# Overlapping the start of the output projection and second layer norm with the last attention step, with the attention-layout and output-bias buffers moved

A Trainium2 kernel in raw Bass, reviewed for correctness before it was run.

## The reference

~~~python
import numpy as np
import jax
import jax.numpy as jnp
def _softmax(x, axis=-1):
    return jax.nn.softmax(x, axis=axis)
def _gelu(x):
    return jax.nn.gelu(x, approximate=True)
def _silu(x):
    return jax.nn.silu(x)
def _sigmoid(x):
    return jax.nn.sigmoid(x)
def _layernorm(x, axis=-1, eps=1e-05):
    m = jnp.mean(x, axis=axis, keepdims=True)
    v = jnp.var(x, axis=axis, keepdims=True)
    return (x - m) / jnp.sqrt(v + eps)
def _scatter_add(tgt, idx, src, axis=0):
    return tgt.at[idx].add(src)
def _segment_sum(src, seg, n):
    return jax.ops.segment_sum(src, seg, n)
kernel_name = 'mk_lm_tower_d1_tok_ids1024_r4_1207b3'
def setup_inputs(seed: int=0):
    np.random.seed(seed)
    _w = jnp.asarray
    def _rec_inputs():
        import jax
        import jax.numpy as jnp
        _rk = jax.random.key(seed)
        x = jax.random.randint(jax.random.fold_in(_rk, 1), (2, 2048), 0, 50257, jnp.int32)
        return x
    x = _rec_inputs()
    def _L0_tok_setup():
        import jax, jax.numpy as jnp
        import numpy as np
        VOCAB, RANK, EMB = (50257, 64, 256)
        key = jax.random.key(seed)
        k1, k2, k3 = jax.random.split(key, 3)
        x = jax.random.randint(k1, (8, 1024), 0, VOCAB)
        A = jax.random.normal(k2, (VOCAB, RANK), dtype=jnp.float32) * 0.02
        B = jax.random.normal(k3, (RANK, EMB), dtype=jnp.float32) * 0.02
        return {'x': x, 'A': A, 'B': B}
    _L0_tok_all = _L0_tok_setup()
    _L0_tok_in = {k: v for k, v in _L0_tok_all.items() if k in ('A', 'B')}
    del _L0_tok_all
    def _L0_attn_setup():
        import jax, jax.numpy as jnp
        import numpy as np
        import math
        N, S, E, H = (4, 1024, 256, 16)
        D = E // H
        key = jax.random.key(seed)
        ks = jax.random.split(key, 9)
        w = 1.0 / math.sqrt(E)
        mk = lambda k, shape: jax.random.normal(k, shape, jnp.float32) * w
        return {'x': jax.random.normal(ks[0], (N, S, E), jnp.float32), 'Wq': mk(ks[1], (E, E)), 'bq': mk(ks[2], (E,)), 'Wk': mk(ks[3], (E, E)), 'bk': mk(ks[4], (E,)), 'Wv': mk(ks[5], (E, E)), 'bv': mk(ks[6], (E,)), 'Wo': mk(ks[7], (E, E)), 'bo': mk(ks[8], (E,))}
    _L0_attn_all = _L0_attn_setup()
    _L0_attn_in = {k: v for k, v in _L0_attn_all.items() if k in ('Wq', 'bq', 'Wk', 'bk', 'Wv', 'bv', 'Wo', 'bo')}
    del _L0_attn_all
    def _L0_ffn_setup():
        import jax, jax.numpy as jnp
        import numpy as np
        CAP_FACTOR = 1.5
        key = jax.random.key(seed)
        ks = jax.random.split(key, 6)
        E, S, D, M = (48, 4, 256, 256)
        K = D // S
        x = jax.random.normal(ks[0], (4, 1024, D), dtype=jnp.float32)
        Wr = jax.random.normal(ks[1], (E, D), dtype=jnp.float32) * 0.02
        W1 = jax.random.normal(ks[2], (E, S, D, M), dtype=jnp.float32) * (1.0 / np.sqrt(D))
        b1 = jnp.zeros((E, S, M), dtype=jnp.float32)
        W2 = jax.random.normal(ks[3], (E, S, M, K), dtype=jnp.float32) * (1.0 / np.sqrt(M))
        b2 = jnp.zeros((E, S, K), dtype=jnp.float32)
        return {'x': x, 'Wr': Wr, 'W1': W1, 'b1': b1, 'W2': W2, 'b2': b2}
    _L0_ffn_all = _L0_ffn_setup()
    _L0_ffn_in = {k: v for k, v in _L0_ffn_all.items() if k in ('Wr', 'W1', 'b1', 'W2', 'b2')}
    del _L0_ffn_all
    return {'x': x, 'L0_tok_A': _L0_tok_in['A'], 'L0_tok_B': _L0_tok_in['B'], 'L0_attn_Wq': _L0_attn_in['Wq'], 'L0_attn_bq': _L0_attn_in['bq'], 'L0_attn_Wk': _L0_attn_in['Wk'], 'L0_attn_bk': _L0_attn_in['bk'], 'L0_attn_Wv': _L0_attn_in['Wv'], 'L0_attn_bv': _L0_attn_in['bv'], 'L0_attn_Wo': _L0_attn_in['Wo'], 'L0_attn_bo': _L0_attn_in['bo'], 'L0_ffn_Wr': _L0_ffn_in['Wr'], 'L0_ffn_W1': _L0_ffn_in['W1'], 'L0_ffn_b1': _L0_ffn_in['b1'], 'L0_ffn_W2': _L0_ffn_in['W2'], 'L0_ffn_b2': _L0_ffn_in['b2']}
def reference(x, L0_tok_A, L0_tok_B, L0_attn_Wq, L0_attn_bq, L0_attn_Wk, L0_attn_bk, L0_attn_Wv, L0_attn_bv, L0_attn_Wo, L0_attn_bo, L0_ffn_Wr, L0_ffn_W1, L0_ffn_b1, L0_ffn_W2, L0_ffn_b2):
    import jax
    import jax.numpy as jnp
    def _L0_tok_ref(x, A, B):
        import jax, jax.numpy as jnp
        import numpy as np
        VOCAB, RANK, EMB = (50257, 64, 256)
        return jnp.einsum('bsr,re->bse', A[x], B)
    def _L0_attn_ref(x, Wq, bq, Wk, bk, Wv, bv, Wo, bo):
        import jax, jax.numpy as jnp
        import numpy as np
        import math
        N, S, E, H = (4, 1024, 256, 16)
        D = E // H
        n, s, e = x.shape
        h, d = (H, D)
        scale = 1.0 / math.sqrt(d)
        def proj(W, b):
            y = jnp.einsum('nse,fe->nsf', x, W) + b
            return y.reshape(n, s, h, d).transpose(0, 2, 1, 3)
        Q = proj(Wq, bq)
        K = proj(Wk, bk)
        V = proj(Wv, bv)
        scores = jnp.einsum('nqhd,nkhd->nhqk', Q, K) * scale
        attn = jax.nn.softmax(scores, axis=-1)
        out = jnp.einsum('nhql,nlhd->nqhd', attn, V)
        out = out.reshape(n, s, e)
        return jnp.einsum('nse,fe->nsf', out, Wo) + bo
    def _L0_ffn_ref(x, Wr, W1, b1, W2, b2):
        import jax, jax.numpy as jnp
        import numpy as np
        CAP_FACTOR = 1.5
        orig_shape = x.shape
        D = x.shape[-1]
        E = Wr.shape[0]
        xf = x.reshape(-1, D)
        T = xf.shape[0]
        cap = int(CAP_FACTOR * T / E)
        logits = xf @ Wr.T
        vals, idx = jax.lax.top_k(logits.T, cap)
        w = jax.nn.softmax(vals, axis=-1)
        xg = xf[idx]
        h = jax.nn.gelu(jnp.einsum('ecd,esdm->ecsm', xg, W1) + b1[:, None], approximate=False)
        y = jnp.einsum('ecsm,esmk->ecsk', h, W2) + b2[:, None]
        y = y.reshape(E, cap, D) * w[..., None]
        out = jnp.zeros_like(xf).at[idx.reshape(-1)].add(y.reshape(-1, D))
        return out.reshape(orig_shape)
    h = _L0_tok_ref(x, L0_tok_A, L0_tok_B)
    h = h + _L0_attn_ref(_layernorm(h, axis=-1), L0_attn_Wq, L0_attn_bq, L0_attn_Wk, L0_attn_bk, L0_attn_Wv, L0_attn_bv, L0_attn_Wo, L0_attn_bo)
    h = h + _L0_ffn_ref(_layernorm(h, axis=-1), L0_ffn_Wr, L0_ffn_W1, L0_ffn_b1, L0_ffn_W2, L0_ffn_b2)
    return h
_drawn_inputs = setup_inputs
def setup_inputs(seed=0):
    import zlib
    import numpy as np
    out = dict(_drawn_inputs(seed))
    spreads = {'L0_ffn_b1': (0.0, 2.0), 'L0_ffn_b2': (0.0, 0.8)}
    factors = {}
    for name, (base, spread) in spreads.items():
        noise = np.random.default_rng([zlib.crc32(name.encode()), seed]).standard_normal(out[name].shape)
        drawn = base * np.exp(spread * noise) if base else spread * noise
        out[name] = jnp.asarray(drawn.astype(out[name].dtype))
    for name, factor in factors.items():
        out[name] = (out[name] * factor).astype(out[name].dtype)
    return out
~~~

## The kernel before

This version passed the check below.

Parts that the change does not touch are left out, as marked.

~~~python
from contextlib import ExitStack
import concourse.bass as bass
from concourse import mybir
P = 128
F32 = mybir.dt.float32
BF16 = mybir.dt.bfloat16
I32 = mybir.dt.int32
U32 = mybir.dt.uint32
ALU = mybir.AluOpType
ACT = mybir.ActivationFunctionType
AX = mybir.AxisListType
LN_EPS = 1e-5
LOWEST = -3.0e38
def wait_from_first(eng, sem, count):
    if isinstance(count, int) and count <= 0:
        return
    eng.wait_ge(sem, count)
def tower_kernel(nc, ids, A, B, WqT, WkT, WvT, WoT, bqkv, bo, WrT, W1, b1T, W2, b2T, out):
    RANK, E = B.shape
    NX, _, EW = W1.shape
    T = ids.shape[0] * ids.shape[1]
    NB, S = 2, T // 2
    NT = T // P
    H, D = 16, E // 16
    NH2 = E // P
    CH = 512
    TC = CH // P
    NC = T // CH
    SUB = 4
    MID = EW // (NH2 * SUB)
    MH = MID // P
    KO = E // SUB
    CAP = int(1.5 * T / NX)
    SCALE = 1.0 / float(D) ** 0.5
    G = CH // 8
    assert CAP == P and NB * NX <= P and NC % 2 == 0 and G == 64 and 8 * D == P and H == D
    h_dram = nc.dram_tensor("h_dram", [T, E], F32).ap()
    qkv_dram = nc.dram_tensor("qkv_dram", [NC, 3, E, CH], F32).ap()
    xn_dram = nc.dram_tensor("xn_dram", [T, E], F32).ap()
    ctx = ExitStack()
    with ctx:
        def sb(name, shape, dt=F32):
            return ctx.enter_context(nc.sbuf_tensor(name, shape, dt))
        def sem(name):
            return ctx.enter_context(nc.semaphore(name))
# ... lines 46 to 48 left out
        WN = EW + SUB * MH * KO
        WS = 12
# ... lines 51 to 57 left out
        ids_sb = sb("ids_sb", [P, NT], I32)
        b_sb = sb("b_sb", [P, 2 * E])
        bqkv_sb = sb("bqkv_sb", [P, 3 * NH2])
        wo_sb = sb("wo_sb", [P, NH2, E])
        wr_sb = sb("wr_sb", [P, NH2, NX])
        bn6 = sb("bn6", [P, 2, 6])
        mean_var = sb("mean_var", [P, 2, 2, 2])
        std = sb("std", [P, 2, 2])
        rstd = sb("rstd", [P, 2])
        rows_sb = sb("rows_sb", [P, 2 * TC, RANK])
        def carve(base, at, n):
            return base[:, at:at + n], at + n
        at = 0
        wqkv_sb, at = carve(work, at, 3 * NH2 * E)
        wqkv_sb = wqkv_sb.rearrange("p (w h e) -> p w h e", w=3, h=NH2)
        xnT, at = carve(work, at, 2 * NH2 * CH)
        xnT = xnT.rearrange("p (k h t) -> p k h t", k=2, h=NH2)
        rowsT, at = carve(work, at, P)
        h_sb, at = carve(work, at, 2 * E)
        h_sb = h_sb.rearrange("p (k e) -> p k e", k=2)
        xn, at = carve(work, at, 2 * E)
        xn = xn.rearrange("p (k e) -> p k e", k=2)
        NR = G // 8 * 8
        prob = sb("prob", [P, 2, NR, H])
        prob_t = sb("prob_t", [P, G * H + 1])
        prob_t_at = (0, G * H // 2 + 1)
        row_max = sb("row_max", [P, 2, NR])
        row_sum = sb("row_sum", [P, 2, NR])
        qkv_sb, at = carve(work, at, 2 * CH)
        qkv_sb = qkv_sb.rearrange("p (k t) -> p k t", k=2)
        assert at <= 5760
        at = 0
        res_sb, at = carve(work, at, 4 * E)
        h2_sb, at = carve(work, at, 4 * E)
        xn2, at = carve(work, at, 4 * E)
        res_sb, h2_sb, xn2 = (v.rearrange("p (k n e) -> p k n e", k=2, n=2) for v in (res_sb, h2_sb, xn2))
        prob_f = prob[:, :, :, :].rearrange("p a g h -> p (a g h)")
        xn2T = prob_f[:, 4 * E:8 * E].rearrange("p (k h t) -> p k h t", k=2, h=NH2)
        bo_sb, _ = carve(rows_sb[:, :, :].rearrange("p k r -> p (k r)"), 0, E)
        att_sb = prob_f[:, 0:4 * E].rearrange("p (k h n r) -> p k h n r", k=2, h=NH2, n=2)
        logits, at = carve(work, at, S)
        LP = 64 + NX
        assert at <= 5760
        y_flat = y_t[:, :, :, :, :].rearrange("p w b h r -> p (w b h r)")
        at = 0
        top, at = carve(y_flat, at, CAP)
        top_at, at = carve(y_flat, at, CAP)
        top_atf, at = carve(y_flat, at, CAP)
        top_hi, at = carve(y_flat, at, CAP)
        top_hi = top_hi.bitcast(U32)
        top_hif, at = carve(y_flat, at, CAP)
        topT, at = carve(y_flat, at, P)
        topiT, at = carve(y_flat, at, P)
        b2_sb, at = carve(y_flat, at, NX * NH2)
        b1_sb, at = carve(y_flat, at, NX * SUB * MH)
        flip, at = carve(y_flat, at, P)
        first_row, at = carve(y_flat, at, P)
        other, at = carve(y_flat, at, P)
# ... lines 116 to 128 left out
        at = 0
        xg, at = carve(work, at, 4 * E)
        xg = xg.rearrange("p (k e) -> p k e", k=4)
        xgT, at = carve(work, at, 2 * E)
        xgT = xgT.rearrange("p (k e) -> p k e", k=2)
        act, at = carve(work, at, 2 * SUB * MH * P)
        act = act.rearrange("p (k s t) -> p k s t", k=2, t=P)
        yT_sb, at = carve(work, at, E)
        y_sb, at = carve(work, at, 4 * E)
        y_sb = y_sb.rearrange("p (k e) -> p k e", k=4)
        assert at <= 5760
        bank = [ctx.enter_context(nc.psum_tensor(f"bank{i}", [P, CH], F32)) for i in range(4)]
        att_ps = ctx.enter_context(nc.psum_tensor("att_ps", [P, 4, CH], F32))
# ... lines 142 to 199 left out
        FIRST = 80
# ... lines 201 to 219 left out
        e_yT = sem("e_yT")
        e_yT_sb = sem("e_yT_sb")
        e_y = sem("e_y")
        e_y_sb = sem("e_y_sb")
        e_out = sem("e_out")
        block = ctx.enter_context(nc.Block())
        h_rows = h_dram.rearrange("(c g u) e -> c g u e", g=G, u=8)
        def store_h(eng, c, j):
            eng.wait_ge(s_h_sb, 2 * c + j + 1)
            for v in range(2):
                eng.dma_start(h_rows[c, :, 4 * j + v:4 * j + 4:2, :], h_sb[G * v:G * v + G, :, :]).then_inc(
                    s_h_st0 if c == 0 else s_h_st, 16)
        def load_weights(eng, e, slot, done):
            eng.dma_start(slot[:, 0:EW], W1[bass.ds(e, 1), :, :].rearrange("a p n -> (a p) n")).then_inc(done, 16)
            eng.dma_start(slot[:, EW:WN], W2[bass.ds(e, 1), :, :].rearrange("a p n -> (a p) n")).then_inc(done, 16)
        def embed_chunks(eng, step):
            step(0, 0, True, False, False)
            step(1, 1, True, True, False)
            step(2, 0, True, True, False)
            step(2, 0, False, False, True)
            step(3, 1, True, True, True)
            with eng.Fori(2, NC // 2) as i:
                for u in range(2):
                    step(2 * i + u, u, True, True, True)
            step(NC, 0, False, True, True)
            step(NC + 1, 1, False, False, True)
        @block.sync
        def _(sp):
            sp.dma_start(ids_sb[:, :], ids).then_inc(s_ids, 16)
            sp.wait_ge(s_bzero, 1)
            for k in range(2):
                sp.dma_start(b_sb[k * RANK:(k + 1) * RANK, k * E:(k + 1) * E], B).then_inc(s_w, 16)
            for n, w in enumerate((WqT, WkT, WvT)):
                sp.dma_start(wqkv_sb[:, n, :, :], w.rearrange("(h p) e -> p h e", p=P)).then_inc(s_w, 16)
            sp.dma_start(bqkv_sb[:, :], bqkv).then_inc(s_w, 16)
            sp.dma_start(wo_sb[:, :, :], WoT.rearrange("(h p) e -> p h e", p=P)).then_inc(s_w, 16)
            sp.dma_start(wr_sb[:, :, :], WrT.rearrange("(h p) e -> p h e", p=P)).then_inc(s_w, 16)
            def operand_source(c, w, t):
                return qkv_dram[bass.ds(c, 1), w, :, G * t:G * t + G]
            def load_k(c, cp):
                sp.wait_ge(s_qkv_st[2], 16 * (c + 1))
                sp.wait_ge(s_qkv_st[3], 16 * (c + 1))
                for u in range(8):
                    if u == 7:
# ... lines 264 to 272 left out
            def load_v(c, cp):
                sp.wait_ge(s_qkv_st[4], 16 * (c + 1))
                sp.wait_ge(s_qkv_st[5], 16 * (c + 1))
                for u in range(8):
                    sp.dma_start(v_bd[cp][H * u:H * u + H, D * u:D * u + D, :],
                                 operand_source(c, 2, u).rearrange("c (h d) g -> (c h) d g", d=D)).then_inc(s_v[cp], 16)
            for j in range(2):
                store_h(sp, 0, j)
            def sp_step(c, cp, front, project, attend):
                if isinstance(c, int) and c == 1:
                    sp.wait_ge(s_zero, 3)
# ... lines 284 to 289 left out
            embed_chunks(sp, sp_step)
            sp.wait_ge(s_h, NT // 2)
            sp.dma_start(bo_sb[:, :], bo.to_broadcast([P, E])).then_inc(s_bo, 16)
            sp.wait_ge(s_qkv, 6 * NC)
            sp.wait_ge(s_h_st, 32 * (NT // 2 - 2))
            def load_res(p, k):
                wait_from_first(sp, t_res_b, p - 1)
                sp.dma_start(res_sb[:, k, :, :], h_dram[bass.ds(p * 2 * P, 2 * P), :].rearrange("(n p) e -> p n e", p=P)
                             ).then_inc(t_res[k], 16)
            def store_pair(p, k):
                sp.wait_ge(t_h2, p + 1)
                sp.dma_start(out[bass.ds(p * 2 * P, 2 * P), :].rearrange("(n p) e -> p n e", p=P), h2_sb[:, k, :, :]
                             ).then_inc(t_h2_st[k], 16)
                sp.wait_ge(t_xn, p + 1)
                sp.dma_start(xn_dram[bass.ds(p * 2 * P, 2 * P), :].rearrange("(n p) e -> p n e", p=P), xn2[:, k, :, :]
                             ).then_inc(t_xn_st[k], 16)
            load_res(0, 0)
            load_res(1, 1)
# ... lines 308 to 314 left out
            for k in range(2):
                store_pair(NT // 2 - 2 + k, k)
            sp.wait_ge(t_att, NT // 2)
            sp.dma_start(b1_sb[:, :], b1T).then_inc(s_b1, 16)
            sp.dma_start(b2_sb[:, :], b2T).then_inc(s_b2, 16)
# ... lines 320 to 329 left out
        def _(pool):
            pool.memset(ident[:, :], 0.0).then_inc(s_id, 1)
            pool.memset(eps[:, :], LN_EPS).then_inc(s_const, 1)
            pool.wait_ge(s_id, 1)
            pool.affine_select(out=ident[:, :], in_=ident[:, :], compare_op=ALU.not_equal, fill=1.0,
                               base=0, pattern=[[-1, P]], channel_multiplier=1).then_inc(s_const, 1)
            def gather(t):
                k = t % (2 * TC)
                if t >= 2 * TC:
                    pool.wait_ge(s_rowsT, (t - 2 * TC) // 2 + 1)
                pool.indirect_dma_start(out=rows_sb[:, k, :], out_offset=None, in_=A,
                                        in_offset=bass.IndirectOffsetOnAxis(ap=ids_sb[:, t:t + 1], axis=0)
# ... lines 342 to 347 left out
            def store_qkv(c, n):
                pool.wait_ge(s_qkv_sb, 6 * c + n + 1)
                pool.dma_start(qkv_dram[c, n // 2, (n % 2) * P:(n % 2) * P + P, :], qkv_sb[:, n % 2, :]
                               ).then_inc(s_qkv_st[n], 16)
            def store_and_gather(c, j):
                if 0 < c < NC:
# ... lines 354 to 363 left out
            for n in (4, 5):
                pool.wait_ge(s_qkv_st[n], 16 * NC)
            pool.wait_ge(s_h_st, 32 * (NT // 2 - 2))
            pool.wait_ge(s_xT_sb, NT // 2)
            pool.memset(logits[0:64, :], LOWEST).then_inc(c_fill, 1)
            def bias_pair(p, k):
                pool.wait_ge(t_res[k], 16 * ((p - k) // 2 + 1))
                if not (isinstance(p, int) and p < 2):
                    pool.wait_ge(t_xn, p - 1)
                    pool.wait_ge(t_h2_st[k], 16 * ((p - k) // 2))
                pool.tensor_tensor(h2_sb[:, k, :, :], res_sb[:, k, :, :], bo_sb[:, :].unsqueeze(1).to_broadcast([P, 2, E]),
                                   ALU.add).then_inc(t_res_b, 1)
            pool.wait_ge(s_bo, 16)
            for k in range(2):
                bias_pair(k, k)
            with pool.Fori(1, NT // 4) as i:
                for k in range(2):
                    bias_pair(2 * i + k, k)
            pool.wait_ge(t_att, NT // 2)
            pool.memset(flip[:, :], 0.0).then_inc(s_id, 1)
            pool.memset(first_row[:, :], 0.0).then_inc(s_id, 1)
# ... lines 385 to 397 left out
            for k in range(2):
                pool.wait_ge(t_xn_st[k], 16 * NT // 4)
                pool.wait_ge(t_h2_st[k], 16 * NT // 4)
            def fetch(e):
                if e >= 4:
# ... lines 403 to 406 left out
            def add_out(e):
# ... lines 408 to 410 left out
                pool.indirect_dma_start(out=out, out_offset=bass.IndirectOffsetOnAxis(ap=tok_idx[:, e:e + 1], axis=0),
                                        in_=y_sb[:, e % 4, :], in_offset=None, compute_op=ALU.add).then_inc(e_out, 16)
            for e in range(NX + 4):
                if e < NX:
# ... lines 415 to 418 left out
        def _(pe):
            pe.wait_ge(s_const, 2)
            pe.wait_ge(s_w, 16 * 8)
            def rows_transpose(c, cp, j):
# ... lines 423 to 426 left out
                pe.transpose(bank[0][:, 0:P], rows_sb[:, slot:slot + 2, :].rearrange("p k r -> p (k r)"),
                             ident[:, :]).then_inc(s_rowsT, 1)
            def embed(c, j):
                pe.wait_ge(s_rowsT_sb, 2 * c + j + 1)
                pe.matmul(bank[0][:, :], rowsT[:, :], b_sb[:, :], start=True, stop=True).then_inc(s_h, 1)
            def xn_transpose(c, j):
                pe.wait_ge(s_xn, 2 * c + j + 1)
# ... lines 434 to 439 left out
            def project(c, cp, n):
                if n == 0:
                    pe.wait_ge(s_xT_sb, 2 * c + 2)
                wait_from_first(pe, s_qkv_sb, 6 * c + n - 1)
                f = (n % 2) * P
                for h in range(NH2):
# ... lines 446 to 448 left out
            def block(half, b):
                return 2 * half + b // 4, slice((b % 4) * P, (b % 4 + 1) * P)
            def scores(c, cp, half):
                if half == 0:
# ... lines 453 to 462 left out
            def prob_transpose(c, half):
                pe.wait_ge(s_exp, 2 * c + half + 1)
                for b in range(8):
                    bk, cols = block(half, b)
                    last = pe.transpose(att_ps[:, bk, cols], prob_f[:, (8 * half + b) * P:(8 * half + b + 1) * P], ident[:, :])
                last.then_inc(s_pt, 1)
            def value_product(c, cp, half):
                if half == 0:
                    pe.wait_ge(s_v[cp], 16 * 8 * ((c - cp) // 2 + 1))
                pe.wait_ge(s_pt_sb, 2 * c + half + 1)
                for b in range(8):
                    bk, cols = block(half, b)
                    for q in range(4):
                        g = 32 * half + 4 * b + q
                        at = prob_t_at[half] + 32 * ((4 * b + q) // 2) + q % 2 - half
                        last = pe.matmul(att_ps[32 * q:32 * q + 32, bk, cols], prob_t[:, at:at + 32], v_bd[cp][:, :, g],
                                         start=True, stop=True)
                last.then_inc(s_pv, 1)
            def out_transpose(c, half):
                pe.wait_ge(s_o, 2 * c + half + 1)
                for b in range(8):
                    bk, cols = block(half, b)
                    last = pe.transpose(att_ps[:, bk, cols], prob_f[:, (8 * half + b) * P:(8 * half + b + 1) * P], ident[:, :])
                last.then_inc(s_ot, 1)
            def pe_step(c, cp, front, proj, attend):
                def proj_half(n):
                    if proj:
                        project(c - 1, 1 - cp, n)
                if front:
                    rows_transpose(c, cp, 0)
                proj_half(0)
                if front:
                    embed(c, 0)
                proj_half(1)
                if attend:
                    scores(c - 2, cp, 0)
                    scores(c - 2, cp, 1)
                if front:
                    rows_transpose(c, cp, 1)
                    xn_transpose(c, 0)
                proj_half(2)
                if front:
                    embed(c, 1)
                if attend:
                    prob_transpose(c - 2, 0)
                proj_half(3)
                if attend:
                    prob_transpose(c - 2, 1)
                    value_product(c - 2, cp, 0)
                proj_half(4)
                if attend:
                    value_product(c - 2, cp, 1)
                if front:
                    xn_transpose(c, 1)
                if attend:
                    out_transpose(c - 2, 0)
                proj_half(5)
                if attend:
                    out_transpose(c - 2, 1)
            embed_chunks(pe, pe_step)
            pe.wait_ge(s_y, 2 * NC)
            pe.wait_ge(s_qkv_sb, 6 * NC)
            def wo_product(p, k):
                pe.wait_ge(t_att, p + 1)
                wait_from_first(pe, t_h2, p - 1)
                for n in range(2):
                    for h in range(NH2):
                        last = pe.matmul(bank[2 + k][:, n * E:(n + 1) * E], att_sb[:, k, h, n, :], wo_sb[:, h, :],
                                         start=(h == 0), stop=(h == NH2 - 1))
                last.then_inc(t_o, 1)
            def xn2_transpose(p, k):
                pe.wait_ge(t_xn, p + 1)
                wait_from_first(pe, t_xT_sb, p - 1)
                for h in range(NH2):
                    for n in range(2):
                        last = pe.transpose(bank[k][:, (2 * h + n) * P:(2 * h + n + 1) * P],
                                            xn2[:, k, n, h * P:(h + 1) * P], ident[:, :])
                last.then_inc(t_xT, 1)
            def router(p, k):
                pe.wait_ge(t_xT_sb, p + 1)
                wait_from_first(pe, t_lg_sb, p - 1)
                for h in range(NH2):
                    last = pe.matmul(att_ps[64 * k:64 * k + NX, k, 0:2 * P], wr_sb[:, h, :], xn2T[:, k, h, :],
                                     start=(h == 0), stop=(h == NH2 - 1))
                last.then_inc(t_lg, 1)
            wo_product(0, 0)
            wo_product(1, 1)
            xn2_transpose(0, 0)
            wo_product(2, 0)
            xn2_transpose(1, 1)
            router(0, 0)
            wo_product(3, 1)
            with pe.Fori(1, NT // 4 - 1) as i:
                for k in range(2):
                    xn2_transpose(2 * i + k, k)
                    router(2 * i + k - 1, 1 - k)
                    wo_product(2 * i + k + 2, k)
            for k in range(2):
                xn2_transpose(NT // 2 - 2 + k, k)
                router(NT // 2 - 3 + k, 1 - k)
            router(NT // 2 - 1, 1)
            pe.wait_ge(t_lg_sb, NT // 2)
            pe.wait_ge(s_const, 6)
            pe.wait_ge(s_other, 2)
# ... lines 567 to 642 left out
        def _(sc):
            def h_copy(c, j):
# ... lines 645 to 648 left out
                else:
                    sc.wait_ge(s_h_st, 32 * (2 * c + j - 2))
                sc.activation(h_sb[:, :, :].rearrange("p k e -> p (k e)"), bank[0][:, :], ACT.Identity).then_inc(s_h_sb, 1)
            def root(c, j):
                sc.wait_ge(s_mv, 4 * c + 2 * j + 2)
                sc.activation(std[:, j, :], mean_var[:, j, :, 1], ACT.Sqrt, bias=eps[:, :]).then_inc(s_std, 1)
            def xT_copy(c, cp, j):
                sc.wait_ge(s_xT, 2 * c + j + 1)
                wait_from_first(sc, s_qkv, 6 * (c - 1))
                sc.activation(xnT[:, cp, :, j * 2 * P:(j + 1) * 2 * P], bank[1][:, :].rearrange("p (h t) -> p h t", h=NH2),
                              ACT.Identity).then_inc(s_xT_sb, 1)
            def bias_add(c, n):
                k = n % 2
                sc.wait_ge(s_qkv, 6 * c + n + 1)
                if n >= 2:
                    sc.wait_ge(s_qkv_st[n - 2], 16 * (c + 1))
                else:
                    wait_from_first(sc, s_qkv_st[n + 4], 16 * c)
                sc.activation(qkv_sb[:, k, :], bank[2 + k][:, :], ACT.Identity, bias=bqkv_sb[:, n:n + 1]).then_inc(s_qkv_sb, 1)
            def exponentials(c, half):
                sc.wait_ge(s_sub, 2 * c + half + 1)
                sc.activation(prob[:, half, :, :], prob[:, half, :, :], ACT.Exp, scale=SCALE).then_inc(s_exp, 1)
            def banks(half, pattern, **sizes):
                return att_ps[:, 2 * half:2 * half + 2, :].rearrange(pattern, **sizes)
            def prob_t_copy(c, half):
                sc.wait_ge(s_pt, 2 * c + half + 1)
                wait_from_first(sc, s_pv, 2 * (c - 1) + half + 1)
                at = prob_t_at[half]
                sc.activation(prob_t[:, at:at + G * H // 2].rearrange("p (r h w) -> p r w h", h=H, w=2),
                              banks(half, "p a (r w h x) -> p (a r) w h x", w=2, h=H, x=2)[:, :, :, :, half],
                              ACT.Identity).then_inc(s_pt_sb, 1)
            def y_out(c, batch, part, half):
                sc.wait_ge(s_ot, 2 * c + half + 1)
                row = y_t[:, :, bass.ds(batch, 1), :, bass.ds(part * 32 + 16 * half, 16)]
                sc.activation(row.rearrange("p w b h r -> p w (b h) r"),
                              banks(half, "p a (r w h x) -> p w h (a r) x", w=2, h=H, x=2)[:, :, :, :, half],
                              ACT.Identity).then_inc(s_y, 1)
            def act_step(c, cp, front, proj, attend):
                def bias_half(n):
                    if proj:
                        bias_add(c - 1, n)
                def y_half(half):
                    if attend:
                        y_out(c - 2, (c - 2) // (NC // NB), (c - 2) % (NC // NB), half)
                bias_half(0)
                if front:
                    h_copy(c, 0)
                bias_half(1)
                if front:
                    root(c, 0)
                if attend:
                    exponentials(c - 2, 0)
                if front:
                    xT_copy(c, cp, 0)
                bias_half(2)
                if front:
                    h_copy(c, 1)
                if attend:
                    exponentials(c - 2, 1)
                    prob_t_copy(c - 2, 0)
                if front:
                    root(c, 1)
                bias_half(3)
                if attend:
                    prob_t_copy(c - 2, 1)
                bias_half(4)
                if front:
                    xT_copy(c, cp, 1)
                y_half(0)
                bias_half(5)
                y_half(1)
            embed_chunks(sc, act_step)
            def root2(p, k):
                sc.wait_ge(t_mv, 2 * p + 2)
                sc.activation(std[:, k, :], mean_var[:, k, :, 1], ACT.Sqrt, bias=eps[:, :]).then_inc(t_std, 1)
            def xn2T_copy(p, k):
                sc.wait_ge(t_xT, p + 1)
                wait_from_first(sc, t_lg, p - 1)
                sc.activation(xn2T[:, k, :, :], bank[k][:, :].rearrange("p (h t) -> p h t", h=NH2), ACT.Identity
                              ).then_inc(t_xT_sb, 1)
            def logits_out(p, k, i):
                sc.wait_ge(t_lg, p + 1)
                sc.activation(logits[64 * k:64 * k + NX, bass.ds(i * 2 * P, 2 * P)], att_ps[64 * k:64 * k + NX, k, 0:2 * P],
                              ACT.Identity).then_inc(t_lg_sb, 1)
            def lay_pair(p, k):
                wait_from_first(sc, t_o, p - 1)
                HP = H // 2
                sc.activation(att_sb[:, k, :, :, :].rearrange("p h n r -> p h (n r)"),
                              y_t[:, :, bass.ds(p // HP, 1), bass.ds(2 * (p % HP), 2), :].rearrange("p h b n r -> p h (b n r)"),
                              ACT.Identity).then_inc(t_att, 1)
            sc.wait_ge(s_y, 2 * NC)
            lay_pair(0, 0)
            lay_pair(1, 1)
            sc.wait_ge(c_fill, 1)
            root2(0, 0)
            for k in range(2):
                lay_pair(k + 2, k)
                root2(k + 1, 1 - k)
                xn2T_copy(k, k)
            logits_out(0, 0, 0)
            with sc.Fori(1, NT // 4 - 1) as i:
                for k in range(2):
                    lay_pair(2 * i + k + 2, k)
                    root2(2 * i + k + 1, 1 - k)
                    xn2T_copy(2 * i + k, k)
                    logits_out(2 * i + k - 1, 1 - k, i - 1 + k)
            for k in range(2):
                p = NT // 2 - 2 + k
                if k == 0:
                    root2(p + 1, 1 - k)
                xn2T_copy(p, k)
                logits_out(p - 1, 1 - k, (p - 1) // 2)
# ... lines 761 to 766 left out
            def gelus(e, k):
                for half in range(2):
# ... lines 769 to 771 left out
                    for q in range(4):
                        n = 4 * half + q
                        last = sc.activation(act[:, k, n, :], h_bank[2 * k + half][:, q * P:(q + 1) * P], ACT.Gelu,
                                             bias=b1_sb[:, bass.ds(e * SUB * MH + n, 1)])
                    last.then_inc(e_act, 1)
            for e in range(2):
# ... lines 778 to 782 left out
        def _(dve):
            dve.memset(prob_t[:, G * H // 2:G * H // 2 + 1], 0.0).then_inc(s_zero, 1)
            dve.memset(b_sb[:, :], 0.0).then_inc(s_bzero, 1)
            dve.memset(k_bd[0][:, :, :], 0.0).then_inc(s_zero, 1)
            def rowsT_copy(c, j):
                dve.wait_ge(s_rowsT, 2 * c + j + 1)
                wait_from_first(dve, s_h, 2 * c + j)
                dve.tensor_copy(rowsT[:, :], bank[0][:, 0:P]).then_inc(s_rowsT_sb, 1)
            def stats(src, p, k, m_bn, m_mv):
                for n in range(2):
                    dve.bn_stats(bn6[:, n, :], src[:, n, :]).then_inc(m_bn, 1)
                dve.wait_ge(m_bn, 2 * p + 2)
                dve.memset(pad[:, 0:1], 0.0)
                for n in range(2):
                    dve.bn_aggr(mean_var[:, k, n, :], bn6[:, n, :]).then_inc(m_mv, 1)
            def norm(src, dst, p, k, m_std, m_rstd, m_out):
                wait_from_first(dve, m_out, p)
                dve.wait_ge(m_std, p + 1)
                dve.reciprocal(rstd[:, :], std[:, k, :]).then_inc(m_rstd, 1)
                dve.wait_ge(m_rstd, p + 1)
                for n in range(2):
                    last = dve.tensor_scalar(dst[:, n, :], src[:, n, :], mean_var[:, k, n, 0:1], rstd[:, n:n + 1],
                                             ALU.subtract, ALU.mult)
                last.then_inc(m_out, 1)
            def pair_stats(c, j):
                dve.wait_ge(s_h_sb, 2 * c + j + 1)
                stats(h_sb, 2 * c + j, j, s_bn, s_mv)
            def pair_norm(c, j):
                wait_from_first(dve, s_xT, 2 * c + j)
                norm(h_sb, xn, 2 * c + j, j, s_std, s_rstd, s_xn)
            def half_of_banks(half):
                return att_ps[:, 2 * half:2 * half + 2, :].rearrange("p a (x h) -> p (a x) h", h=H)
            def across(v, half):
                return v[:, half, :].unsqueeze(2).to_broadcast([P, NR, H])
            def less_max(c, half):
                n = 2 * c + half
                dve.wait_ge(s_sc, n + 1)
                dve.tensor_reduce(row_max[:, half, :], half_of_banks(half), axis=AX.X, op=ALU.max).then_inc(s_max, 1)
                dve.wait_ge(s_max, n + 1)
                wait_from_first(dve, s_ot, n - 1)
                dve.tensor_tensor(prob[:, half, :, :], half_of_banks(half), across(row_max, half),
                                  ALU.subtract).then_inc(s_sub, 1)
            def sums(c, half):
                n = 2 * c + half
                dve.wait_ge(s_exp, n + 1)
                dve.tensor_reduce(row_sum[:, half, :], prob[:, half, :, :], axis=AX.X, op=ALU.add).then_inc(s_sum, 1)
                dve.wait_ge(s_sum, n + 1)
                dve.reciprocal(row_sum[:, half, :], row_sum[:, half, :]).then_inc(s_rsum, 1)
            def over_sum(c, half):
                n = 2 * c + half
                dve.wait_ge(s_rsum, n + 1)
                dve.wait_ge(s_pv, n + 1)
                dve.tensor_tensor(prob[:, half, :, :], half_of_banks(half), across(row_sum, half), ALU.mult).then_inc(s_o, 1)
            def dve_step(c, cp, front, proj, attend):
                def zero_v(part):
                    if isinstance(c, int) and c == 1:
                        dve.memset(v_bd[1][:, part * 32:part * 32 + 32, :], 0.0).then_inc(s_zero1, 1)
                if front:
                    rowsT_copy(c, 0)
                    pair_stats(c, 0)
                    pair_norm(c, 0)
                zero_v(0)
                zero_v(1)
                if attend:
                    less_max(c - 2, 0)
                if front:
                    rowsT_copy(c, 1)
                if attend:
                    less_max(c - 2, 1)
                    sums(c - 2, 0)
                if front:
                    pair_stats(c, 1)
                if attend:
                    sums(c - 2, 1)
                if front:
                    pair_norm(c, 1)
                zero_v(2)
                zero_v(3)
                if attend:
                    over_sum(c - 2, 0)
                    over_sum(c - 2, 1)
            embed_chunks(dve, dve_step)
            def out_sum(p, k):
                dve.wait_ge(t_o, p + 1)
                dve.wait_ge(t_res_b, p + 1)
                dve.tensor_tensor(h2_sb[:, k, :, :], bank[2 + k][:, :].rearrange("p (n e) -> p n e", n=2),
                                  h2_sb[:, k, :, :], ALU.add).then_inc(t_h2, 1)
                dve.wait_ge(t_h2, p + 1)
                stats(h2_sb[:, k, :, :], p, k, t_bn, t_mv)
            def out_norm(p, k):
                if not (isinstance(p, int) and p < 2):
                    dve.wait_ge(t_xn_st[k], 16 * ((p - k) // 2))
                wait_from_first(dve, t_xT, p - 1)
                norm(h2_sb[:, k, :, :], xn2[:, k, :, :], p, k, t_std, t_rstd, t_xn)
            for k in range(2):
                out_sum(k, k)
                out_norm(k, k)
            with dve.Fori(1, NT // 4) as i:
                for k in range(2):
                    out_sum(2 * i + k, k)
                    out_norm(2 * i + k, k)
            dve.wait_ge(t_lg_sb, NT // 2)
            dve.wait_ge(t_att, NT // 2)
            steps = CAP // 8
            top_u = top_at[:, :].bitcast(U32)
            chain = [0]
            def link(ins):
                chain[0] += 1
                ins.then_inc(c_dve, 1)
                dve.wait_ge(c_dve, chain[0])
            c_max = ctx.enter_context(nc.semaphore("c_max"))
            c_pad = ctx.enter_context(nc.semaphore("c_pad"))
            c_rep = ctx.enter_context(nc.semaphore("c_rep"))
# ... lines 896 to 920 left out
            dve.tensor_copy(top_hif[0:LP, :], top_hi[0:LP, :]).then_inc(c_top, 1)
            dve.tensor_scalar(top_atf[64:LP, :], top_atf[64:LP, :], float(2 * P), None, ALU.add).then_inc(c_top, 1)
            dve.wait_ge(c_top, 4)
            dve.tensor_tensor(top_atf[0:LP, :], top_atf[0:LP, :], top_hif[0:LP, :], ALU.add).then_inc(c_top, 1)
            dve.wait_ge(c_T, 2)
            dve.tensor_copy(topT[:, 0:LP], bank[0][:, 0:LP]).then_inc(c_T_sb, 1)
# ... lines 927 to 936 left out
            link(dve.tensor_tensor(sel_if[:, :], sel_if[:, :], sel_mask[:, :], ALU.mult))
            dve.tensor_tensor(tok_idx[:, :], sel_if[:, :], rev_if[:, :], ALU.add).then_inc(c_done, 1)
            link(dve.tensor_tensor(sel_v[:, :], bank[2][:, 0:NX], topT[:, 0:NX], ALU.max))
            link(dve.tensor_copy(sel_max[:, :], bank[2][:, 128:128 + NX]))
# ... lines 941 to 950 left out
            def yT_copy(e, k):
                dve.wait_ge(e_yT, e + 1)
                wait_from_first(dve, e_y, e)
                for h in range(NH2):
                    dve.tensor_scalar(yT_sb[:, h * P:(h + 1) * P], bank[2 + k][:, h * P:(h + 1) * P],
                                      b2_sb[:, bass.ds(NH2 * e + h, 1)], None, ALU.add).then_inc(e_yT_sb, 1)
            def y_out(e, k, s):
                dve.wait_ge(e_y, e + 1)
# ... lines 959 to 981 left out
def kernel(x, L0_tok_A, L0_tok_B, L0_attn_Wq, L0_attn_bq, L0_attn_Wk, L0_attn_bk, L0_attn_Wv, L0_attn_bv,
# ... lines 983 to 986 left out
    P_ = 128
    c = np.ascontiguousarray
    x, A, B = np.asarray(x), np.asarray(L0_tok_A), np.asarray(L0_tok_B)
    E = B.shape[1]
    W1, W2 = np.asarray(L0_ffn_W1), np.asarray(L0_ffn_W2)
    NX, SUB, _, MID = W1.shape
    K = W2.shape[3]
# ... lines 994 to 1007 left out
    args = [nc.dram_tensor(n, a.shape, mybir.dt.from_np(a.dtype), kind="ExternalInput").ap() for n, a in arrays.items()]
    args.append(nc.dram_tensor("out", (x.size, E), F32, kind="ExternalOutput").ap())
# ... lines 1010 to 1013 left out
~~~

## The change

The change hides the start of the second phase behind the tail of attention. In the last pipeline step, Act lays out pairs 0 and 1 of batch 0, PE multiplies them by `Wo` while it would otherwise wait for the softmax, and DVE and Act run the residual sum and layer norm of pair 0 between the remaining attention operations. To free `prob` for attention, `att_sb` becomes two buffers: one in the dead `qkv_sb` part of `work`, and one over `rows_sb`. The output bias moves to `b_sb`, which is dead once the embedding is done.

~~~diff
--- before.py
+++ after.py
@@ -92,12 +92,14 @@
         xn2, at = carve(work, at, 4 * E)
         res_sb, h2_sb, xn2 = (v.rearrange("p (k n e) -> p k n e", k=2, n=2) for v in (res_sb, h2_sb, xn2))
         prob_f = prob[:, :, :, :].rearrange("p a g h -> p (a g h)")
         xn2T = prob_f[:, 4 * E:8 * E].rearrange("p (k h t) -> p k h t", k=2, h=NH2)
-        bo_sb, _ = carve(rows_sb[:, :, :].rearrange("p k r -> p (k r)"), 0, E)
-        att_sb = prob_f[:, 0:4 * E].rearrange("p (k h n r) -> p k h n r", k=2, h=NH2, n=2)
+        bo_sb, _ = carve(b_sb, 0, E)
         logits, at = carve(work, at, S)
         LP = 64 + NX
+        att0, at = carve(work, at, 2 * E)
+        att_sb = [v.rearrange("p (h n r) -> p h n r", h=NH2, n=2)
+                  for v in (att0, rows_sb[:, :, :].rearrange("p k r -> p (k r)"))]
         assert at <= 5760
         y_flat = y_t[:, :, :, :, :].rearrange("p w b h r -> p (w b h r)")
         at = 0
         top, at = carve(y_flat, at, CAP)
@@ -231,8 +233,10 @@
                     s_h_st0 if c == 0 else s_h_st, 16)
         def load_weights(eng, e, slot, done):
             eng.dma_start(slot[:, 0:EW], W1[bass.ds(e, 1), :, :].rearrange("a p n -> (a p) n")).then_inc(done, 16)
             eng.dma_start(slot[:, EW:WN], W2[bass.ds(e, 1), :, :].rearrange("a p n -> (a p) n")).then_inc(done, 16)
+        def is_last(c):
+            return isinstance(c, int) and c == NC + 1
         def embed_chunks(eng, step):
             step(0, 0, True, False, False)
             step(1, 1, True, True, False)
             step(2, 0, True, True, False)
@@ -483,54 +487,57 @@
                 for b in range(8):
                     bk, cols = block(half, b)
                     last = pe.transpose(att_ps[:, bk, cols], prob_f[:, (8 * half + b) * P:(8 * half + b + 1) * P], ident[:, :])
                 last.then_inc(s_ot, 1)
-            def pe_step(c, cp, front, proj, attend):
-                def proj_half(n):
-                    if proj:
-                        project(c - 1, 1 - cp, n)
-                if front:
-                    rows_transpose(c, cp, 0)
-                proj_half(0)
-                if front:
-                    embed(c, 0)
-                proj_half(1)
-                if attend:
-                    scores(c - 2, cp, 0)
-                    scores(c - 2, cp, 1)
-                if front:
-                    rows_transpose(c, cp, 1)
-                    xn_transpose(c, 0)
-                proj_half(2)
-                if front:
-                    embed(c, 1)
-                if attend:
-                    prob_transpose(c - 2, 0)
-                proj_half(3)
-                if attend:
-                    prob_transpose(c - 2, 1)
-                    value_product(c - 2, cp, 0)
-                proj_half(4)
-                if attend:
-                    value_product(c - 2, cp, 1)
-                if front:
-                    xn_transpose(c, 1)
-                if attend:
-                    out_transpose(c - 2, 0)
-                proj_half(5)
-                if attend:
-                    out_transpose(c - 2, 1)
-            embed_chunks(pe, pe_step)
-            pe.wait_ge(s_y, 2 * NC)
-            pe.wait_ge(s_qkv_sb, 6 * NC)
             def wo_product(p, k):
                 pe.wait_ge(t_att, p + 1)
                 wait_from_first(pe, t_h2, p - 1)
                 for n in range(2):
                     for h in range(NH2):
-                        last = pe.matmul(bank[2 + k][:, n * E:(n + 1) * E], att_sb[:, k, h, n, :], wo_sb[:, h, :],
+                        last = pe.matmul(bank[2 + k][:, n * E:(n + 1) * E], att_sb[k][:, h, n, :], wo_sb[:, h, :],
                                          start=(h == 0), stop=(h == NH2 - 1))
                 last.then_inc(t_o, 1)
+            def pe_step(c, cp, front, proj, attend):
+                def proj_half(n):
+                    if proj:
+                        project(c - 1, 1 - cp, n)
+                if front:
+                    rows_transpose(c, cp, 0)
+                proj_half(0)
+                if front:
+                    embed(c, 0)
+                proj_half(1)
+                if attend:
+                    scores(c - 2, cp, 0)
+                    scores(c - 2, cp, 1)
+                if is_last(c):
+                    pe.wait_ge(s_qkv_sb, 6 * NC)
+                    wo_product(0, 0)
+                    wo_product(1, 1)
+                if front:
+                    rows_transpose(c, cp, 1)
+                    xn_transpose(c, 0)
+                proj_half(2)
+                if front:
+                    embed(c, 1)
+                if attend:
+                    prob_transpose(c - 2, 0)
+                proj_half(3)
+                if attend:
+                    prob_transpose(c - 2, 1)
+                    value_product(c - 2, cp, 0)
+                proj_half(4)
+                if attend:
+                    value_product(c - 2, cp, 1)
+                if front:
+                    xn_transpose(c, 1)
+                if attend:
+                    out_transpose(c - 2, 0)
+                proj_half(5)
+                if attend:
+                    out_transpose(c - 2, 1)
+            embed_chunks(pe, pe_step)
+            pe.wait_ge(s_y, 2 * NC)
             def xn2_transpose(p, k):
                 pe.wait_ge(t_xn, p + 1)
                 wait_from_first(pe, t_xT_sb, p - 1)
                 for h in range(NH2):
@@ -544,10 +551,8 @@
                 for h in range(NH2):
                     last = pe.matmul(att_ps[64 * k:64 * k + NX, k, 0:2 * P], wr_sb[:, h, :], xn2T[:, k, h, :],
                                      start=(h == 0), stop=(h == NH2 - 1))
                 last.then_inc(t_lg, 1)
-            wo_product(0, 0)
-            wo_product(1, 1)
             xn2_transpose(0, 0)
             wo_product(2, 0)
             xn2_transpose(1, 1)
             router(0, 0)
@@ -682,15 +687,30 @@
                 row = y_t[:, :, bass.ds(batch, 1), :, bass.ds(part * 32 + 16 * half, 16)]
                 sc.activation(row.rearrange("p w b h r -> p w (b h) r"),
                               banks(half, "p a (r w h x) -> p w h (a r) x", w=2, h=H, x=2)[:, :, :, :, half],
                               ACT.Identity).then_inc(s_y, 1)
+            def root2(p, k):
+                sc.wait_ge(t_mv, 2 * p + 2)
+                sc.activation(std[:, k, :], mean_var[:, k, :, 1], ACT.Sqrt, bias=eps[:, :]).then_inc(t_std, 1)
+            def lay_pair(p, k):
+                wait_from_first(sc, t_o, p - 1)
+                HP = H // 2
+                sc.activation(att_sb[k].rearrange("p h n r -> p h (n r)"),
+                              y_t[:, :, bass.ds(p // HP, 1), bass.ds(2 * (p % HP), 2), :].rearrange("p h b n r -> p h (b n r)"),
+                              ACT.Identity).then_inc(t_att, 1)
             def act_step(c, cp, front, proj, attend):
                 def bias_half(n):
                     if proj:
                         bias_add(c - 1, n)
                 def y_half(half):
                     if attend:
                         y_out(c - 2, (c - 2) // (NC // NB), (c - 2) % (NC // NB), half)
+                if is_last(c):
+                    for n in (4, 5):
+                        sc.wait_ge(s_qkv_st[n], 16 * NC)
+                    sc.wait_ge(s_rowsT, NT // 2)
+                    lay_pair(0, 0)
+                    lay_pair(1, 1)
                 bias_half(0)
                 if front:
                     h_copy(c, 0)
                 bias_half(1)
@@ -710,18 +730,17 @@
                     root(c, 1)
                 bias_half(3)
                 if attend:
                     prob_t_copy(c - 2, 1)
+                if is_last(c):
+                    root2(0, 0)
                 bias_half(4)
                 if front:
                     xT_copy(c, cp, 1)
                 y_half(0)
                 bias_half(5)
                 y_half(1)
             embed_chunks(sc, act_step)
-            def root2(p, k):
-                sc.wait_ge(t_mv, 2 * p + 2)
-                sc.activation(std[:, k, :], mean_var[:, k, :, 1], ACT.Sqrt, bias=eps[:, :]).then_inc(t_std, 1)
             def xn2T_copy(p, k):
                 sc.wait_ge(t_xT, p + 1)
                 wait_from_first(sc, t_lg, p - 1)
                 sc.activation(xn2T[:, k, :, :], bank[k][:, :].rearrange("p (h t) -> p h t", h=NH2), ACT.Identity
@@ -729,19 +748,10 @@
             def logits_out(p, k, i):
                 sc.wait_ge(t_lg, p + 1)
                 sc.activation(logits[64 * k:64 * k + NX, bass.ds(i * 2 * P, 2 * P)], att_ps[64 * k:64 * k + NX, k, 0:2 * P],
                               ACT.Identity).then_inc(t_lg_sb, 1)
-            def lay_pair(p, k):
-                wait_from_first(sc, t_o, p - 1)
-                HP = H // 2
-                sc.activation(att_sb[:, k, :, :, :].rearrange("p h n r -> p h (n r)"),
-                              y_t[:, :, bass.ds(p // HP, 1), bass.ds(2 * (p % HP), 2), :].rearrange("p h b n r -> p h (b n r)"),
-                              ACT.Identity).then_inc(t_att, 1)
             sc.wait_ge(s_y, 2 * NC)
-            lay_pair(0, 0)
-            lay_pair(1, 1)
             sc.wait_ge(c_fill, 1)
-            root2(0, 0)
             for k in range(2):
                 lay_pair(k + 2, k)
                 root2(k + 1, 1 - k)
                 xn2T_copy(k, k)
@@ -832,37 +842,8 @@
                 n = 2 * c + half
                 dve.wait_ge(s_rsum, n + 1)
                 dve.wait_ge(s_pv, n + 1)
                 dve.tensor_tensor(prob[:, half, :, :], half_of_banks(half), across(row_sum, half), ALU.mult).then_inc(s_o, 1)
-            def dve_step(c, cp, front, proj, attend):
-                def zero_v(part):
-                    if isinstance(c, int) and c == 1:
-                        dve.memset(v_bd[1][:, part * 32:part * 32 + 32, :], 0.0).then_inc(s_zero1, 1)
-                if front:
-                    rowsT_copy(c, 0)
-                    pair_stats(c, 0)
-                    pair_norm(c, 0)
-                zero_v(0)
-                zero_v(1)
-                if attend:
-                    less_max(c - 2, 0)
-                if front:
-                    rowsT_copy(c, 1)
-                if attend:
-                    less_max(c - 2, 1)
-                    sums(c - 2, 0)
-                if front:
-                    pair_stats(c, 1)
-                if attend:
-                    sums(c - 2, 1)
-                if front:
-                    pair_norm(c, 1)
-                zero_v(2)
-                zero_v(3)
-                if attend:
-                    over_sum(c - 2, 0)
-                    over_sum(c - 2, 1)
-            embed_chunks(dve, dve_step)
             def out_sum(p, k):
                 dve.wait_ge(t_o, p + 1)
                 dve.wait_ge(t_res_b, p + 1)
                 dve.tensor_tensor(h2_sb[:, k, :, :], bank[2 + k][:, :].rearrange("p (n e) -> p n e", n=2),
@@ -873,11 +854,44 @@
                 if not (isinstance(p, int) and p < 2):
                     dve.wait_ge(t_xn_st[k], 16 * ((p - k) // 2))
                 wait_from_first(dve, t_xT, p - 1)
                 norm(h2_sb[:, k, :, :], xn2[:, k, :, :], p, k, t_std, t_rstd, t_xn)
-            for k in range(2):
-                out_sum(k, k)
-                out_norm(k, k)
+            def dve_step(c, cp, front, proj, attend):
+                def zero_v(part):
+                    if isinstance(c, int) and c == 1:
+                        dve.memset(v_bd[1][:, part * 32:part * 32 + 32, :], 0.0).then_inc(s_zero1, 1)
+                if front:
+                    rowsT_copy(c, 0)
+                    pair_stats(c, 0)
+                    pair_norm(c, 0)
+                zero_v(0)
+                zero_v(1)
+                if attend:
+                    less_max(c - 2, 0)
+                if front:
+                    rowsT_copy(c, 1)
+                if attend:
+                    less_max(c - 2, 1)
+                    sums(c - 2, 0)
+                if front:
+                    pair_stats(c, 1)
+                if attend:
+                    sums(c - 2, 1)
+                if is_last(c):
+                    out_sum(0, 0)
+                if front:
+                    pair_norm(c, 1)
+                zero_v(2)
+                zero_v(3)
+                if attend:
+                    over_sum(c - 2, 0)
+                if is_last(c):
+                    out_norm(0, 0)
+                if attend:
+                    over_sum(c - 2, 1)
+            embed_chunks(dve, dve_step)
+            out_sum(1, 1)
+            out_norm(1, 1)
             with dve.Fori(1, NT // 4) as i:
                 for k in range(2):
                     out_sum(2 * i + k, k)
                     out_norm(2 * i + k, k)
~~~

## The check

The check is the build for the chip, then a run in the instruction-level simulator with its race detector on. The run must end, and the outputs must be finite and agree with the reference within bounds. The ways it can end:

A. it passes
B. a data race: two accesses to the same memory (SBUF, PSUM or DRAM) that nothing orders, a PSUM bank conflict among them
C. a semaphore race: a wait that different increments can meet, or an increment or clear that is not ordered with a wait and can change what the wait sees
D. deadlock or hang: instructions wait on each other for ever, whether the build finds the cycle, the simulator stops, or the run times out
E. NaN or inf turns up in an output or on the way
F. wrong values: finite, but they differ from the reference by more than the check allows
G. a read of memory that was never written or still holds another tile's data, or an access out of bounds
H. the build refuses the kernel: no space, an operand or instruction that the hardware rules do not allow, or a check of the builder such as low-precision accumulation
I. the chip stops the program with an error

## The review, before the run

Sizes: T=4096, NT=32, NC=8, NH2=2, CH=512. `is_last(c)` is true only for the literal call `step(NC + 1, 1, False, False, True)`. The loop steps pass register expressions, so each hoisted piece is emitted once.

**att0.** `logits` occupies `work` 3072..5120, so `att0` is 5120..5632, within the 5760 assert. It overlaps `qkv_sb` slot 0 (4736..5248) and slot 1 (5248..5760). Their last readers are the Pool stores n=4 and n=5 of chunk 7. Act waits `s_qkv_st[n], 16 * NC` for both; earlier n are covered by the waits in `bias_add`. The Pool `logits` memset stops at 5120. Safe.

**att_sb[1] over rows_sb.** It has 8*64 = 512 columns, which is 2*2*128. PE is the last reader, with 16 transposes, and Act waits `s_rowsT, NT // 2` = 16. Each gather was awaited by its transpose. The bias no longer lives here. Safe.

**bo_sb over b_sb.** Its last reader is `embed`, which increments `s_h` 16 times. SP keeps `sp.wait_ge(s_h, NT // 2)` before the DMA, and Pool waits `s_bo`. Safe.

**y_t read early.** Pairs 0 and 1 read batch 0, heads 0..3, which need chunks 0..3 (`s_y` 8). The same engine wrote them, and program order alone is not enough. The score products overwrite `att_ps`, which `y_out` reads, so PE must wait on `s_y` (that line is left out). The chain through `s_sc`, `s_sub` and `exponentials(6, …)` then tells Act that `y_out` is complete through about chunk 5. The recent `y_out` of chunk 6 writes batch 1, which is disjoint.

**Banks 2 and 3.** The last readers are `bias_add(7, 4)` and `bias_add(7, 5)`. PE now waits `s_qkv_sb, 6 * NC` = 48 before `wo_product(0, 0)`. `wo_product(2, 0)` still waits `t_h2` 1, and `lay_pair(2, 0)` still waits `t_o` 1.

**Deadlock.** The step-9 orders are:
- Act: lay 0, lay 1, exp 0, exp 1, prob_t 0, prob_t 1, root2, y 0, y 1.
- PE: scores, wo 0, wo 1, prob transposes, value products, out transposes.
- DVE: two `less_max`, two `sums`, `out_sum(0, 0)`, `over_sum` 0, `out_norm(0, 0)`, `over_sum` 1.

The lays need only finished stores and row transposes. `out_sum` needs `t_o` 1, which PE issues after scores, and `t_res_b` 1. The latter needs `load_res(0, 0)`, the bias DMA and the Pool memset, whose visible waits (`s_h`, `s_qkv`, `s_h_st`, `s_xT_sb`, `s_qkv_st`) are all met by step 8. `root2(0, 0)` needs `t_mv` 2 from that `out_sum`. `out_norm` needs `t_std` 1, and `root2` waits only on work DVE has already passed. `over_sum` 0 needs `s_pv` 15, which does not depend on `root2`. No cycle.

**Statistics buffers.** `bn6`, `mean_var`, `std` and `rstd` were last used in step 7, and the step-8 attention chain orders that. `norm` reads `h2_sb` after `t_h2` and reads `mean_var` through `t_std`. Pairs 0 and 1 keep their relative order.

**xn2 and h2_sb over wqkv_sb and xnT.** All projections precede `t_o` on PE, and SP waits `s_qkv` 48 before `load_res`. `xn2T` still lies in `prob` half 1, but Act writes it only after `s_y` 16. PE also keeps `s_y` 16 before the router uses `att_ps`.

**Counts.** `t_att`, `t_o`, `t_h2`, `t_mv` and `t_std` get the same totals in the same order. Each has one incrementing engine, so no wait becomes ambiguous.

**Build and numerics.** The list-indexed `att_sb[k]` has the shapes of the former slices, and `wo_product`, `root2`, `lay_pair`, `out_sum` and `out_norm` are defined before their steps. The arithmetic is unchanged.

**Least trusted place.** `t_h2` 1 and `t_xn` 1 used to imply that attention had ended, and now they do not. A left-out weight load into memory last used by attention that relied on either would race. The visible consumers (`store_pair`, `bias_pair`, `wo_product`, `xn2_transpose`) do not touch attention memory on that basis or hold their own wait. From `t_h2` 2 on, `s_pv` 16 is implied.

Chances: A 86%, B 7%, C 1%, D 2%, E 0.5%, F 1.5%, G 1%, H 0.9%, I 0.1%.

Forecast: A

## The result

The version passed the check.

## Which parts matter

Each of these was run through the same check:

- the change without its part at lines 836 to 879 (from `def dve_step(c, cp, front, proj, attend):`) of the kernel before: passed the check

## Why

The new version passes. The arithmetic is unchanged, so the questions are ordering and storage lifetime in the one step where `is_last(c)` holds. The slips named below were not run.

**`att_sb` and `prob`.** The old buffer was `prob_f[:, 0:4 * E]`, which is exactly softmax half 0. The new lays run before `exponentials(7, 0)`, while `less_max(7, 0)` on DVE writes that half, with no order between them. Keeping the old address would have been a race. The move to `att0` and `rows_sb` is what makes the early lays possible.

**`att0` over `qkv_sb`.** `logits` ends at column 5120 of `work`, so `att0` is 5120..5632. The two `qkv_sb` slots are 4736..5248 and 5248..5760, so it touches both. Their last readers are the Pool stores n=4 and n=5 of chunk 7. Act waits `sc.wait_ge(s_qkv_st[n], 16 * NC)` for both. Attention on chunk 6 does not need those stores, so dropping the wait would have left the lay free to overwrite them in flight.

**`rows_sb` and `b_sb`.** The 16 row transposes are the last readers of `rows_sb`, and `sc.wait_ge(s_rowsT, NT // 2)` covers all of them. The embedding matmul reads `b_sb` 16 times, and SP still waits `sp.wait_ge(s_h, NT // 2)` before it loads the bias there.

**Banks 2 and 3.** `bias_add(7, 4)` and `bias_add(7, 5)` read them last. `pe.wait_ge(s_qkv_sb, 6 * NC)` moved along with the two products and counts all 48 copies.

**The cycle that was avoided.** In DVE order, `out_norm(0, 0)` stands before `over_sum(c - 2, 1)` and waits for `t_std`. In Act order, `root2(0, 0)` stands before `y_half(0)` and `y_half(1)`.

Suppose `root2` had stayed after `embed_chunks(sc, act_step)`. Act would stop in `y_half(1)`, waiting for `s_ot` 16. That needs `s_o` 16 from `over_sum(7, 1)`, behind the stopped `out_norm`. So the new DVE order needs the `root2` move.

The reverse does not hold, and a run decides it. With the DVE part left out, DVE finishes both `over_sum` calls before `out_sum(0, 0)`. Those need `s_pv` 16, hence `s_pt_sb` 16 from `prob_t_copy(7, 1)`, which Act issues before `root2`. That version passed. Placing `root2` before `prob_t_copy(7, 1)` would have closed a cycle in that version.

**Statistics.** Step 7 used `bn6`, `mean_var`, `std` and `rstd` last. `out_sum(0, 0)` waits `t_o` 1, which PE gives only after `s_qkv_sb` 48. That follows the projections, `s_xT_sb` 16 and the last `s_xn`.

**Not settled.** The old lays stood behind `sc.wait_ge(s_y, 2 * NC)`. The new ones read batch 0 of `y_t` without that wait. One chain back to `y_out(3, 1)` runs through waits in `scores` that are left out; another runs through printed waits, on `s_exp` in `prob_transpose` and on `s_pt` in `prob_t_copy`. The pass does not tell which chain satisfied the race detector. The body of SP's last step is also left out. A wait there on chunk 7's `s_y` would hold back the bias, and so `t_res_b` and `out_sum(0, 0)`. The pass excludes a deadlock of that kind. The one variant run removes only the DVE order, so the new addresses and the PE and Act moves were tested only together.

## On a chip

The pass does not show that the overlap saves time on a chip, and nothing shown measures it. The lays read `y_t` written earlier by the same engine; the Trainium skill's page "VectorE: DVE Perf Modes" reports a same-engine write followed by a read with no semaphore giving stale data on trn2, for Vector operations and for a ScalarE accumulator result. By the code the last writer, `y_out(3, 1)`, ends step 5 and the reader starts step 9, with a semaphore chain between them through `s_exp` and `s_pt`.

## The review in hindsight

The forecast was right. The deciding step was writing out the last step's order for Act, PE and DVE and checking each wait against what the other engine had already issued, above all "`root2` waits only on work DVE has already passed". The column arithmetic for `att0` against both `qkv_sb` slots closed the main storage question.

Two places were thinner. For the statistics buffers the review cites "the step-8 attention chain" and no line. The visible and firmer chain is `t_o` 1, behind `s_qkv_sb` 48, behind the projections that need the last `s_xn`. The deadlock part also stops at "No cycle" without saying that `root2` must precede `y_half(1)` once `out_norm(0, 0)` stands before `over_sum(7, 1)`, which is the real coupling between the Act and DVE edits.

The argument for `y_t` rests on a wait the review itself marked as left out. That was stated openly and is a fair limit.

## What to carry to other kernels

When work from a later phase is hoisted into the tail of an earlier one, list every buffer it touches and find the last access of the earlier phase in the new order, because a phase-end wait that used to cover it may now come later. Here the address move, the store waits and the bank wait each replaced part of such cover. Write the order of all engines in the merged step and test each wait against it. A move on one engine may need a move on another while the reverse does not, as the run without the DVE part shows for one direction.
